# A change to a kernel

A Trainium2 kernel in raw Bass for eight cores. Each change is traced through the code before it is run; then its result is given, and at the end why.

## The inputs

From the reference program:

~~~python
kernel_name = 'mk_seq_preln_d1_jaxref_2048_5c7816'
def setup_inputs(seed: int = 0):
    np.random.seed(seed)
    _w = jnp.asarray
    def _L0_attn_setup():
        import jax, jax.numpy as jnp
        import numpy as np
        B, S, H = (2, 2048, 2048)
        NH, HD = (16, H // 16)
        WINDOW = 1024
        THETA = 10000.0
        EPS = 1e-06
        def rmsnorm(x, w):
            var = jnp.mean(jnp.square(x), axis=-1, keepdims=True)
            return x * jax.lax.rsqrt(var + EPS) * w
        def rope(x, cos, sin):
            d2 = x.shape[-1] // 2
            x1, x2 = (x[..., :d2], x[..., d2:])
            c = cos[None, :, None, :]
            s = sin[None, :, None, :]
            return jnp.concatenate([x1 * c - x2 * s, x2 * c + x1 * s], axis=-1)
        key = jax.random.key(seed)
        k1, k2, k3 = jax.random.split(key, 3)
        sc = 1.0 / np.sqrt(H)
        return {'hidden_states': jax.random.normal(k1, (B, S, H), dtype=jnp.float32), 'Wqkv': jax.random.normal(k2, (H, 3 * H), dtype=jnp.float32) * sc, 'q_norm_w': jnp.ones((H,), dtype=jnp.float32), 'k_norm_w': jnp.ones((H,), dtype=jnp.float32), 'Wo': jax.random.normal(k3, (H, H), dtype=jnp.float32) * sc}
    _L0_attn_in = _L0_attn_setup()
    def _L0_ffn_setup():
        import jax, jax.numpy as jnp
        import numpy as np
        def ternary_quantize(t, threshold, scale):
            return jnp.where(t > threshold, scale, jnp.where(t < -threshold, -scale, 0.0)).astype(t.dtype)
        key = jax.random.key(seed)
        k1, k2, k3 = jax.random.split(key, 3)
        B, S, D = (4, 4096, 2048)
        x = jax.random.normal(k1, (B, S, D), dtype=jnp.float32)
        weight = jax.random.normal(k2, (D, D), dtype=jnp.float32) * 0.02
        rram_variation = jax.random.normal(k3, (D, D), dtype=jnp.float32) * 0.05
        return {'x': x, 'weight': weight, 'rram_variation': rram_variation}
    _L0_ffn_in = _L0_ffn_setup()
    _d = {
        "L0_attn_hidden_states": _L0_attn_in["hidden_states"],
        "L0_attn_Wqkv": _L0_attn_in["Wqkv"],
        "L0_attn_q_norm_w": _L0_attn_in["q_norm_w"],
        "L0_attn_k_norm_w": _L0_attn_in["k_norm_w"],
        "L0_attn_Wo": _L0_attn_in["Wo"],
        "L0_ffn_weight": _L0_ffn_in["weight"],
        "L0_ffn_rram_variation": _L0_ffn_in["rram_variation"],
    }
    _x0 = _d["L0_attn_hidden_states"]
    _d["L0_attn_hidden_states"] = jax.random.normal(jax.random.fold_in(jax.random.key(seed), 1), (1, 8192, 2048), dtype=_x0.dtype)
    del _x0
    return _d
~~~

## The kernel

This version passes the check below. Parts that the changes do not touch are left out, as marked.

~~~python
import numpy as np
import ml_dtypes
import concourse.bass as bass
import concourse.mybir as mybir
from concourse.bass_utils import run_bass_kernel_spmd
F32 = mybir.dt.float32
BF16 = mybir.dt.bfloat16
AF = mybir.ActivationFunctionType
ALU = mybir.AluOpType
bfdt = ml_dtypes.bfloat16
NCORES = 8
S, D = 8192, 2048
NH = 16
NT = 16
NQ = 8
LN_EPS = 1e-5
RMS_EPS = 1e-6
THETA = 10000.0
NEG = -1e30
V0, Q0, K0, V1, V2, V3, END = 0, 16, 48, 112, 128, 144, 160
BLOCKS = ([(8, V0, Q0)] + [(c, Q0 + 8 * c, Q0 + 8 * (c + 1)) for c in range(4)]
          + [(4 + c, K0 + 16 * c, K0 + 16 * (c + 1)) for c in range(4)]
          + [(9, V1, V2), (10, V2, V3), (11, V3, END)])
HEADS = [12, 13, 14, 15, 0, 1, 2, 3, 4, 5, 6, 7, 8, 9, 10, 11]
POS = {h: p for p, h in enumerate(HEADS)}
VLAG = 1
NSTEP = NH * NQ
NPAIR = NSTEP // 2
NFF = 64
NFF_B = 44
NFF_K = 56
FF_LATE = {6: 56, 7: 57, 8: 58, 9: 59, 15: 60, 16: 61, 17: 62, 18: 63}
FF_AT = {}
ROPEQ_AT = {}
def plan():
# ... lines 36 to 41 left out
    for g in range(53, 96):
        if g not in ROPEQ_AT:
            slots += [g] * (2 if g == 64 else 1)
    slots += list(range(97, 109))
    assert len(slots) == NFF_K and sum(g < 96 for g in slots) == NFF_B
# ... lines 47 to 49 left out
def build_nc():
    nc = bass.Bass("TRN2", target_bir_lowering=False)
    x_d = nc.dram_tensor("x_all", [NT * 128, D], F32, kind="ExternalInput").ap()
    wqkv_d = nc.dram_tensor("wqkv", [12, 128, 8192], F32, kind="ExternalInput").ap()
    wo_d = nc.dram_tensor("wo", [4, 128, 8192], F32, kind="ExternalInput").ap()
    wfT_d = nc.dram_tensor("wfT", [4, 128, 8192], F32, kind="ExternalInput").ap()
    rrT_d = nc.dram_tensor("rrT", [4, 128, 8192], F32, kind="ExternalInput").ap()
    qkw_d = nc.dram_tensor("qkw", [128, 2 * NH], F32, kind="ExternalInput").ap()
    cos_d = nc.dram_tensor("cosT", [128, 2048], F32, kind="ExternalInput").ap()
    sin_d = nc.dram_tensor("sinT", [128, 2048], F32, kind="ExternalInput").ap()
    role_d = nc.dram_tensor("role", [1, 1], mybir.dt.int32, kind="ExternalInput").ap()
    mask_d = nc.dram_tensor("mask", [128, 1280], BF16, kind="ExternalInput").ap()
    y_d = nc.dram_tensor("y", [NQ * 128, D], F32, kind="ExternalOutput").ap()
    vhbm = nc.dram_tensor("vhbm", [3, 128, 8192], BF16, kind="Internal").ap()
    qhbm = nc.dram_tensor("qhbm", [NH, 128, 1024], BF16, kind="Internal").ap()
    ffhbm = nc.dram_tensor("ffhbm", [4, 128, 8192], BF16, kind="Internal").ap()
    ident_dram = nc.inline_tensor(np.eye(128, dtype=bfdt), name="ident_c")
    ones_dram = nc.inline_tensor(np.ones((128, 128), dtype=bfdt), name="ones_c")
    bias_np = np.tile(np.array([LN_EPS, RMS_EPS, 128.0 * RMS_EPS], dtype=np.float32)[None, :], (128, 1))
    bias_dram = nc.inline_tensor(bias_np, name="bias_c")
    def sb(name, shape, dtype):
        return nc.alloc_sbuf_tensor(name, shape, dtype).ap()
    RA = sb("RA", [128, 32768], BF16)
    RB = sb("RB", [128, 32768], BF16)
    RC = sb("RC", [128, 16384], BF16)
    RW = sb("RW", [128, 16384], BF16)
# ... lines 76 to 78 left out
    ident = sb("ident", [128, 128], BF16)
    ones = sb("ones", [128, 128], BF16)
    qkw = sb("qkw_s", [128, 2 * NH], F32)
    bias = sb("bias", [128, 3], F32)
    bnst = sb("bnst", [128, 48], F32)
    mv = sb("mv", [128, 4], F32)
    std = sb("std", [128, 2], F32)
    rs = sb("rs", [128, 2], F32)
    nmr = sb("nmr", [128, 2], F32)
    negm = sb("negm", [128, 8], F32)
    rowsum = sb("rowsum", [128, 8], F32)
    rinv = sb("rinv", [128, 8], F32)
    thr = sb("thr", [128, 4], F32)
    role = sb("role_s", [1, 1], mybir.dt.int32)
    ps = nc.alloc_psum_tensor("ps", [128, 4096], F32).ap()
    psb = ps.bitcast(BF16)
    nc.const_aps.register(F32, LN_EPS, bias[:, 0:1])
    nc.const_aps.register(F32, RMS_EPS, bias[:, 1:2])
    nc.const_aps.register(F32, 128.0 * RMS_EPS, bias[:, 2:3])
    RA32, RB32, RC32, RW32 = (r.bitcast(F32) for r in (RA, RB, RC, RW))
    stg32 = stg.bitcast(F32)
    def xslot(t):
        return RB32[:, 2048 * (t % 4):2048 * (t % 4 + 1)]
    def xln(t):
        return RB[:, 16384 + 2048 * (t % 2):16384 + 2048 * (t % 2 + 1)]
    def xlnT(d, tok, n):
        return RA[:, 2048 * d + tok:2048 * d + tok + n]
    def rows(region, width, off, stride, n, m):
        return bass.AP(region.tensor, off, [[width, 128], [stride, n], [1, m]])
    def bank(b):
        return ps[:, 512 * b:512 * (b + 1)]
    def bankb(b, n):
        return psb[:, 1024 * b:1024 * b + n]
    def vbank(g):
        return bank({END - 6: 5, END - 5: 6, END - 4: 5, END - 3: 6, END - 2: 7, END - 1: 7}.get(g, g % 3))
    def wslot(b):
        return RW[:, 8192 * (b % 2):8192 * (b % 2 + 1)]
    def kT(h, tok, n):
        return RB[:, 2048 * h + tok:2048 * h + tok + n]
    def qT(p, tok, n):
        return RC[:, 1024 * p + tok:1024 * p + tok + n]
    def vstg(n):
        return stg[:, 512 * (n % 4):512 * (n % 4 + 1)]
    QACC = [3, 4]
    KACC = [6, 7, 3, 4]
    ONESB = [5, 5, 5, 6, 7, 3]
# ... lines 125 to 133 left out
    def sqs(n):
        return sq[:, 512 * (n % 2):512 * (n % 2 + 1)]
    def fw(k):
        if k < NFF_B // 2:
            return RB32[:, 12288 + 1024 * (k % 2):12288 + 1024 * (k % 2 + 1)]
        return RC32[:, 4096 + 1024 * (k % 2):4096 + 1024 * (k % 2 + 1)]
    def fr(k):
        if k < NFF_B // 2:
            return RB32[:, 14336 + 1024 * (k % 2):14336 + 1024 * (k % 2 + 1)]
        return RC32[:, 6144 + 1024 * (k % 2):6144 + 1024 * (k % 2 + 1)]
    def fo(u):
        if u >= NFF_K:
            return stg[:, 2048 + 512 * (u % 4):2048 + 512 * (u % 4 + 1)]
        return stg[:, 512 * (u % 8):512 * (u % 8 + 1)]
    mask_first, mask_last, mask_all = RW[:, 0:128], RW[:, 128:256], RW[:, 256:1280]
    def sm(n):
        c = 640 + 1152 * (n % 2)
        return RW32[:, c:c + 1152]
    sqb = sq.bitcast(BF16)
    def place(n, l):
        if n % 2 == 0:
            return 8 if l == 4 else l - (l > 4)
        return 0 if l == 4 else l + (l < 4)
    def prob(n):
        if n % 7 == 2:
            return stg[:, 2560:3712]
        if n % 7 == 3:
            return sqb[:, 0:1152]
        o = (5888, 7040, 0, 0, 10752, 11904, 13056)[n % 7]
        return RW[:, o:o + 1152]
    def pT_place(m):
        return (stg, 4096, 0) if m % 2 == 0 else (RW, 16384, 8192)
    def pT_even(m):
        r, w, o = pT_place(m)
        return rows(r, w, o, 256, 8, 128)
    def pT_odd_words(m):
        r, w, o = pT_place(m)
        return rows(stg32 if w == 4096 else RW32, w // 2, (o + 384) // 2, 128, 8, 64)
    def pT_ninth_words(m):
        r, w, o = pT_place(m)
        return rows(stg32 if w == 4096 else RW32, w // 2, (o + 2048) // 2, 192, 2, 64)
    def pT_in(m, u):
        r, w, o = pT_place(m)
        c0, c1 = (0, 128) if u == 0 else (128, 256) if u == 9 else (0, 256)
        return r[:, o + 256 * u + c0:o + 256 * u + c1]
    VBASE = [0, 8192, 24576]
    def vtile(h, t):
        c, o = h // 4, 128 * (h % 4)
        if c == 3:
            return RC[:, 8192 + 512 * t + o:8192 + 512 * t + o + 128]
        return RA[:, VBASE[c] + 512 * t + o:VBASE[c] + 512 * t + o + 128]
    def scores(n):
        return ps[:, 0:1152] if n % 2 == 0 else ps[:, 1408:2560]
    WOB = [24576, 0, 8192, 16384]
    def x2(j, c0, n):
        return RA32[:, 2048 * j + c0:2048 * j + c0 + n]
    def xq(j):
        return stg[:, 2048 * (j % 2):2048 * (j % 2 + 1)]
    def ffw(c, d):
        if c < 2:
            return RW[:, 8192 * c + 512 * d:8192 * c + 512 * (d + 1)]
        return RB[:, 8192 * (c - 2) + 512 * d:8192 * (c - 2) + 512 * (d + 1)]
    def sem(name):
        return nc.alloc_semaphore(name)
    c_in = [sem(f"c_in{i}") for i in range(5)]
    x_in = [sem(f"x_in{i}") for i in range(4)]
    ln_bn, ln_aggr, ln_std, ln_rcp, ln_rs, ln_out = (sem(n) for n in ("ln_bn", "ln_aggr", "ln_std", "ln_rcp", "ln_rs", "ln_out"))
    xt6_pe, xt7_pe, xt6_out, xt7_out = (sem(n) for n in ("xt6_pe", "xt7_pe", "xt6_out", "xt7_out"))
    w_in = [[sem(f"w_in{s}{k}") for k in range(4)] for s in range(2)]
    pj_mm, pj_free = sem("pj_mm"), sem("pj_free")
    v0_spill = [sem(f"v0_spill{i}") for i in range(4)]
    v_spill = [sem(f"v_spill{i}") for i in range(4)]
    rms_acc, hl_out, ones_mm, rms_std, tab = (sem(n) for n in ("rms_acc", "hl_out", "ones_mm", "rms_std", "tab"))
    rms_ln = sem("rms_ln")
    qtab_in = [sem("qtab_in0"), sem("qtab_in1")]
# ... lines 209 to 222 left out
        sem(n) for n in ("even_pe", "odd_pe", "ninth_pe", "even_out", "odd_out", "ninth_out", "pv_mm", "o_out"))
# ... lines 224 to 227 left out
        sem(n) for n in ("wo_mm", "x2_out", "l2_bn", "l2_aggr", "l2_std", "l2_thr", "l2_gt", "xq_out"))
    ff_mm, y_res = sem("ff_mm"), sem("y_res")
    xq_T = [sem("xq_T0"), sem("xq_T1")]
    y_out = [sem("y_out0"), sem("y_out1")]
    with nc.Block() as block:
        @block.sync
        def _(e):
            e.dma_start(out=bias[:], in_=bias_dram.ap()).then_inc(c_in[0], 16)
            e.dma_start(out=role[:], in_=role_d).then_inc(c_in[4], 16)
            e.dma_start(out=xslot(0), in_=x_d[0:128, :]).then_inc(x_in[0], 16)
            e.dma_start(out=ident[:], in_=ident_dram.ap()).then_inc(c_in[1], 16)
            e.dma_start(out=xslot(1), in_=x_d[128:256, :]).then_inc(x_in[1], 16)
            e.dma_start(out=ones[:], in_=ones_dram.ap()).then_inc(c_in[2], 16)
            e.wait_ge(w_in[0][2], 16)
            for t in range(2, NT):
                if t == 4:
                    e.dma_start(out=qkw[:], in_=qkw_d).then_inc(c_in[3], 16)
                if t >= 4:
                    e.wait_ge(ln_out, t - 3)
                e.dma_start(out=xslot(t), in_=x_d[128 * t:128 * (t + 1), :]).then_inc(x_in[t % 4], 16)
            def ff_load(k):
                c, i = divmod(k, 8)
                if k >= 2:
                    e.wait_ge(ff_out, 2 * k - 2)
                e.dma_start(out=fw(k), in_=wfT_d[c][:, 1024 * i:1024 * (i + 1)]).then_inc(fw_in[k % 2], 16)
                e.dma_start(out=fr(k), in_=rrT_d[c][:, 1024 * i:1024 * (i + 1)]).then_inc(fr_in[k % 2], 16)
            e.wait_ge(pj_mm, Q0 + 2)
            ff_load(0)
            e.wait_ge(pj_mm, Q0 + 4)
            ff_load(1)
            for g in range(Q0, V1):
                if g == Q0 + 20:
                    e.dma_start(out=q_rawc, in_=cos_d[:, 1024:2048]).then_inc(qtab_in[0], 16)
                    e.dma_start(out=q_raws, in_=sin_d[:, 1024:2048]).then_inc(qtab_in[1], 16)
                for u in FF_AT.get(g, []):
                    if u % 2 and u // 2 + 2 < NFF_K // 2:
                        if u // 2 + 2 == NFF_B // 2:
                            e.wait_ge(q_spill[1], 16 * 8)
# ... lines 266 to 277 left out
            for g in range(V1, V3):
                c, t = 1 + (g - V1) // 16, g % 16
                if g < V1 + 4:
                    s = slice(512 * t, 512 * (t + 1))
                    e.dma_start(out=k_rawc[:, s], in_=cos_d[:, s]).then_inc(ktab_in[t], 16)
                    e.dma_start(out=k_raws[:, s], in_=sin_d[:, s]).then_inc(ktab_in[t], 16)
                e.wait_ge(pj_free, g + 1)
                e.dma_start(out=vhbm[c][:, 512 * t:512 * (t + 1)], in_=vstg(g)).then_inc(v_spill[g % 4], 16)
            e.wait_ge(pj_mm, V3)
            e.dma_start(out=RW[:, 0:1280], in_=mask_d).then_inc(mask_in, 16)
            e.wait_ge(k_rope, 32)
            e.dma_start(out=rows(RC, 16384, 4096, 1024, 4, 1024),
                        in_=bass.AP(qhbm.tensor, 4 * 131072, [[1024, 128], [131072, 4], [1, 1024]])).then_inc(q_back[0], 16)
            e.wait_ge(pj_mm, END)
            for i in range(4):
                e.wait_ge(v0_spill[i], 16 * 4)
                e.wait_ge(v_spill[i], 16 * 8)
            for c, n in ((0, 4), (1, 18)):
                e.wait_ge(pv_mm, n)
                e.dma_start(out=RA[:, VBASE[c]:VBASE[c] + 8192], in_=vhbm[c]).then_inc(v_back[c], 16)
            e.wait_ge(pv_mm, 32)
            e.dma_start(out=rows(RC, 16384, 8192, 1024, 8, 1024),
                        in_=bass.AP(qhbm.tensor, 8 * 131072, [[1024, 128], [131072, 8], [1, 1024]])).then_inc(q_back[1], 16)
            e.wait_ge(pv_mm, 48)
            e.dma_start(out=RA[:, VBASE[2]:VBASE[2] + 8192], in_=vhbm[2]).then_inc(v_back[2], 16)
            for j in (4, 5):
                e.dma_start(out=x2(j, 0, 2048), in_=x_d[1024 + 128 * j:1152 + 128 * j, :]).then_inc(xr_in[j], 16)
            for c, j0 in ((0, 0), (1, 2), (2, 6)):
                e.wait_ge(pv_mm, 64 + 32 * c)
                for j in (j0, j0 + 1):
                    e.dma_start(out=x2(j, 0, 2048), in_=x_d[1024 + 128 * j:1152 + 128 * j, :]).then_inc(xr_in[j], 16)
            for i in range(2):
                e.wait_ge(ff_spill[i], 16 * 7)
# ... lines 311 to 313 left out
            for j in range(NQ):
                e.wait_ge(xq_out, j + 1)
                e.dma_start_transpose(out=rows(RC, 16384, 128 * j, 1024, 16, 128), in_=xq(j)).then_inc(xq_T[j % 2], 16)
            e.wait_ge(wo_mm, 32)
            e.dma_start(out=RB[:, 0:8192], in_=ffhbm[2]).then_inc(ff_back[2], 16)
# ... lines 319 to 327 left out
        def _(e):
            def w_load(b):
                c, g0, g1 = BLOCKS[b]
                if b >= 2:
                    e.wait_ge(pj_mm, BLOCKS[b - 2][2] + (6 if b == 9 else 0))
                for k in range(4):
                    if b == 10 and k == 3:
                        e.wait_ge(tab, 12)
                        ffl_load(28)
                        ffl_load(29)
                    if (6 <= b <= 8 and k) or b == 10:
                        e.wait_ge(pj_mm, BLOCKS[b - 2][2] + 3 * k + (2 if b == 10 else 0))
                    e.dma_start(out=wslot(b)[:, 2048 * k:2048 * (k + 1)],
                                in_=wqkv_d[c][:, 2048 * k:2048 * (k + 1)]).then_inc(w_in[b % 2][k], 16)
            w_load(0)
            for t in range(NT):
                if t == 10:
                    e.wait_ge(ln_out, 13)
                    w_load(1)
                e.wait_ge(pj_free, t + 1)
                e.dma_start(out=vhbm[0][:, 512 * t:512 * (t + 1)], in_=vstg(t)).then_inc(v0_spill[t % 4], 16)
            def ffl_load(k):
                c, i = divmod(k, 8)
                e.dma_start(out=fw(k), in_=wfT_d[c][:, 1024 * i:1024 * (i + 1)]).then_inc(fwl_in[k % 2], 16)
                e.dma_start(out=fr(k), in_=rrT_d[c][:, 1024 * i:1024 * (i + 1)]).then_inc(frl_in[k % 2], 16)
            def ffl_store(q):
                e.wait_ge(ff_out, 4 * q + 4)
                e.dma_start(out=ffhbm[q // 4][:, 2048 * (q % 4):2048 * (q % 4 + 1)],
                            in_=stg[:, 2048:4096]).then_inc(ffl_spill[q % 2], 16)
            for b in range(2, 11):
                w_load(b)
            e.wait_ge(ff_out, 58)
            ffl_load(30)
            ffl_store(14)
            ffl_load(31)
            w_load(11)
            ffl_store(15)
            def wo_load(c, k):
                e.dma_start(out=RB[:, WOB[c] + 2048 * k:WOB[c] + 2048 * (k + 1)],
                            in_=wo_d[c][:, 2048 * k:2048 * (k + 1)]).then_inc(wo_in[c], 16)
            for n in range(NSTEP):
                e.wait_ge(p_rcp, n + 1)
                e.tensor_scalar(out=prob(n), in0=prob(n), scalar1=rinv[:, n % 8:n % 8 + 1], scalar2=1.0, op0=ALU.mult,
                                op1=ALU.mult).then_inc(p_out, 1)
                if n >= 36 and n % 32 in (4, 8, 12, 16):
                    c = n // 32 - 1
                    e.wait_ge(s_mm, 32 * (c + 1))
                    wo_load(c, n % 32 // 4 - 1)
                if n in (106, 114, 122):
                    k = (n - 106) // 8
                    e.wait_ge(s_mm, 8 * (13 + k))
                    wo_load(3, k)
            e.wait_ge(s_mm, NSTEP)
            wo_load(3, 3)
        @block.tensor
        def _(e):
            e.wait_ge(c_in[1], 16)
            def w_wait(b, k):
                e.wait_ge(w_in[b % 2][k], 16 * (b // 2 + 1))
            def bank_free(g):
                if g >= 3:
                    e.wait_ge(pj_free, g - 2)
            def v_group(b, g, t):
                if g < END - 6:
                    bank_free(g)
                elif g == END - 6:
                    e.wait_ge(rms_std, 6)
                elif g in (END - 4, END - 3):
                    e.wait_ge(pj_free, g - 1)
                elif g == END - 1:
                    e.wait_ge(pj_free, g)
                for d in range(16):
                    if t == 0 and d % 4 == 0:
                        w_wait(b, d // 4)
                    m = e.matmul(vbank(g), xlnT(d, 128 * t, 128), wslot(b)[:, 512 * d:512 * (d + 1)],
                                 start=(d == 0), stop=(d == 15))
                m.then_inc(pj_mm, 1)
            def qk_group(b, g, hh, tok, first):
                bank_free(g)
                for d in range(16):
                    if first and d % 4 == 0:
                        w_wait(b, d // 4)
                    m = e.matmul(bank(g % 3), wslot(b)[:, 512 * d + 128 * hh:512 * d + 128 * (hh + 1)],
                                 xlnT(d, tok, 512), start=(d == 0), stop=(d == 15))
                m.then_inc(pj_mm, 1)
            def sum_rows(n, hl):
                if n == 0:
                    e.wait_ge(c_in[2], 16)
                e.wait_ge(hl_out, 2 * (n + 1))
                if n in (1, 2):
                    e.wait_ge(rms_std, n)
                e.matmul(bank(ONESB[n]), ones[:], hl[0], start=True, stop=False)
                e.matmul(bank(ONESB[n]), ones[:], hl[1], start=False, stop=True).then_inc(ones_mm, 1)
            e.wait_ge(c_in[4], 16)
            has_halo = e.value_load(role[0:1, 0:1])
            def program(halo):
                for t in range(NT + VLAG):
                    if t < NT:
                        e.wait_ge(ln_out, t + 1)
                        for d in range(16):
                            if d == 0 and t >= 1:
                                e.wait_ge(xt6_out, t)
                            if d == 8 and t >= 1:
                                e.wait_ge(xt7_out, t)
                            m = e.transpose(psb[:, 6144 + 128 * d:6144 + 128 * (d + 1)], xln(t)[:, 128 * d:128 * (d + 1)], ident[:])
                            if d == 7:
                                m.then_inc(xt6_pe, 1)
                        m.then_inc(xt7_pe, 1)
                    if t >= VLAG:
                        e.wait_ge(xt6_out, t - VLAG + 1)
                        e.wait_ge(xt7_out, t - VLAG + 1)
                        v_group(0, t - VLAG, t - VLAG)
                for c in range(4):
                    for hh in range(4):
                        for g in range(2):
                            qk_group(1 + c, Q0 + 8 * c + 2 * hh + g, hh, 1024 + 512 * g, hh == 0 and g == 0)
                for c in range(4):
                    for hh in range(4):
                        for g in range(4):
                            n = K0 + 16 * c + 4 * hh + g
                            qk_group(5 + c, n, hh, 512 * g, hh == 0 and g == 0)
                            if n == 49:
                                sum_rows(0, q_hl[0:2])
                            if n == 51:
                                sum_rows(1, q_hl[2:4])
                for c in range(3):
                    for t in range(NT if c < 2 else NT - 4):
                        n = V1 + 16 * c + t
                        v_group(9 + c, n, t)
                        if n in (113, 114):
                            for g in (2 * (n - 113), 2 * (n - 113) + 1):
                                sum_rows(2 + g, k_hl[2 * g:2 * g + 2])
                def q_ap(n):
                    p, j = divmod(n, NQ)
                    return qT(p, 128 * j, 128)
# ... lines 463 to 477 left out
                def s_ready(n):
                    p, j = divmod(n, NQ)
                    if j == 0:
                        e.wait_ge(k_rope, 2 * (p + 1))
                    if n == 32:
                        e.wait_ge(q_back[0], 16)
                    if n == 64:
                        e.wait_ge(q_back[1], 16)
                def s_wide(n):
                    if n % 2:
                        s_ready(n)
                    if n % 2 == 0:
                        s_part(n, 0, 0, 4)
                        s_part(n, -128, 5, 9).then_inc(s_mm, 1)
                    else:
                        s_part(n, 1536, 0, 4)
                        s_part(n, 1408, 5, 9)
                def s_last(n):
                    if n % 2 == 0:
                        s_ready(n)
                        s_part(n, 512, 4, 5)
                    else:
                        s_part(n, 896, 4, 5).then_inc(s_mm, 1)
                e.wait_ge(mask_in, 16)
                e.wait_ge(pj_free, END - 6)
                def wo_part(n, p0, p1):
                    j, c = divmod(n, 4)
                    for p in range(p0, p1):
                        h = HEADS[p]
                        m = e.matmul(bank(n % 4), qT(p, 128 * j, 128), RB[:, WOB[c] + 512 * h:WOB[c] + 512 * (h + 1)],
                                     start=(p == 0), stop=(p == NH - 1))
                    if p1 == NH:
                        m.then_inc(wo_mm, 1)
# ... lines 511 to 524 left out
                def t_tile(col, n, l):
                    b = 128 * place(n, l)
                    return e.transpose(psb[:, col:col + 128], prob(n)[:, b:b + 128], ident[:])
                def t_even(m):
                    e.wait_ge(p_out, 2 * m + 1)
                    if m == 0:
                        e.wait_ge(pj_free, END - 3)
                    else:
                        e.wait_ge(ninth_out, m)
                    for l in range(8):
                        mm = t_tile(5120 + 128 * l, 2 * m, l)
                    mm.then_inc(even_pe, 1)
                def t_ninth(m):
                    e.wait_ge(p_out, 2 * m + 2)
                    e.wait_ge(even_out, m + 1)
                    t_tile(5120, 2 * m, 8)
                    t_tile(5248, 2 * m + 1, 8).then_inc(ninth_pe, 1)
                def t_odd(m):
                    if m == 0:
                        e.wait_ge(pj_free, END - 2)
                    else:
                        e.wait_ge(odd_out, m)
                    for l in range(8):
                        mm = t_tile(6144 + 128 * l, 2 * m + 1, l)
                    mm.then_inc(odd_pe, 1)
                def attention():
# ... lines 551 to 554 left out
                    for k in range(NPAIR + 4):
# ... lines 556 to 568 left out
                        if k >= 4:
                            if k == 4:
                                e.wait_ge(pj_free, END)
                            pv_part(k - 4)
                        if 0 <= k - 2 < NPAIR:
# ... lines 574 to 599 left out
                for c in range(4):
                    for j in range(NQ):
# ... lines 602 to 610 left out
                        for d in range(16):
                            m = e.matmul(bank((n + 4) % 8), qT(d, 128 * j, 128), ffw(c, d), start=(d == 0), stop=(d == 15))
                        m.then_inc(ff_mm, 1)
            with e.If(has_halo == 0):
# ... lines 615 to 618 left out
        def _(e):
            e.wait_ge(c_in[0], 16)
            def v_evac(g):
                e.wait_ge(pj_mm, g + 1)
                if g < Q0 and g >= 4:
                    e.wait_ge(v0_spill[g % 4], 16 * (g // 4))
                if g == V1:
                    e.wait_ge(ff_spill[0], 16 * 7)
                if V1 + 4 <= g < V3:
                    e.wait_ge(v_spill[g % 4], 16 * ((g - V1) // 4))
                dst = vstg(g) if g < V3 else RC[:, 8192 + 512 * (g - V3):8192 + 512 * (g - V3 + 1)]
                e.copy(dst, vbank(g)).then_inc(pj_free, 1)
            for t in range(NT + VLAG + 1):
                if t < NT:
                    e.wait_ge(ln_aggr, t + 1)
                    e.activation(out=std[:, t % 2:t % 2 + 1], in_=mv[:, 2 * (t % 2) + 1:2 * (t % 2) + 2], func=AF.Sqrt,
                                 bias=LN_EPS).then_inc(ln_std, 1)
                if 1 <= t <= NT:
                    e.wait_ge(xt7_pe, t)
                    e.copy(rows(RA, 32768, 2048 * 8 + 128 * (t - 1), 2048, 8, 128),
                           bankb(7, 1024)).then_inc(xt7_out, 1)
                if t < NT:
                    e.wait_ge(ln_rs, t + 1)
                    if t >= 2:
                        e.wait_ge(xt7_pe, t - 1)
                    e.activation(out=xln(t), in_=xslot(t), func=AF.Identity, scale=rs[:, t % 2:t % 2 + 1],
                                 bias=nmr[:, t % 2:t % 2 + 1]).then_inc(ln_out, 1)
                if t >= VLAG + 1:
                    v_evac(t - VLAG - 1)
            def rms_log(n, dst, scale, b):
                e.wait_ge(ones_mm, n + 1)
                e.activation(out=dst, in_=bank(ONESB[n]), func=AF.Ln, scale=scale, bias=b).then_inc(rms_ln, 1)
            def rms_root(n, dst):
                e.wait_ge(rms_ln, n + 1)
                e.activation(out=dst, in_=dst, func=AF.Exp, scale=-0.5).then_inc(rms_std, 1)
            e.wait_ge(c_in[3], 16)
            for g in range(Q0, V1):
                k = g - Q0
                if g < K0:
                    h, tg = k // 2, k % 2
                    dst, wcol = qT(POS[h], 512 * tg, 512), qkw[:, h:h + 1]
                else:
                    h, tg = (g - K0) // 4, (g - K0) % 4
                    dst, wcol = kT(h, 512 * tg, 512), qkw[:, NH + h:NH + h + 1]
                e.wait_ge(pj_mm, g + 1)
                if g == K0 + 32:
                    e.wait_ge(ones_mm, 2)
# ... lines 666 to 672 left out
                if k >= 2:
                    e.wait_ge(rms_acc, k - 1)
                e.activation(out=sqs(k), in_=bank(g % 3), func=AF.Square).then_inc(pj_free, 1)
                if g == 50:
                    rms_log(0, q_root[0], 1.0 / 16.0, 128.0 * RMS_EPS)
# ... lines 678 to 697 left out
            def p_part(i):
                e.wait_ge(s_max, i + 1)
                if i >= 7 and i % 2:
                    e.wait_ge(ninth_pe, (i - 7) // 2 + 1)
                elif i >= 7:
                    e.wait_ge(odd_pe, (i - 7) // 2 + 1)
                if i >= 8:
                    e.wait_ge(p_rcp, i - 7)
                e.activation(out=prob(i), in_=sm(i), func=AF.Exp, scale=-1.0, bias=negm[:, i % 8:i % 8 + 1],
                             accum_out=rowsum[:, i % 8:i % 8 + 1]).then_inc(p_exp, 1)
# ... lines 708 to 710 left out
            for k in range(NPAIR + 4):
# ... lines 712 to 716 left out
                if 0 <= m < NPAIR:
                    e.wait_ge(ninth_pe, m + 1)
                    if m >= 2:
                        e.wait_ge(pv_mm, 2 * m - 2)
                    e.copy(pT_ninth_words(m), ps[:, 2560:2688].rearrange("p (l c) -> p l c", l=2)).then_inc(ninth_out, 1)
                    e.wait_ge(odd_pe, m + 1)
                    e.copy(pT_odd_words(m), ps[:, 3072:3584].rearrange("p (l c) -> p l c", l=8)).then_inc(odd_out, 1)
                if k < NPAIR:
                    p_part(2 * k + 1)
                if k < 2:
                    v_evac(END - 3 + 2 * k)
                if k >= 5 and k % 2:
                    qd = (k - 5) // 2
                    e.wait_ge(pv_mm, 4 * qd + 4)
                    e.copy(qT(qd // 2, 512 * (qd % 2), 512), bank(7)).then_inc(o_out, 1)
            for j in range(NQ):
                e.wait_ge(l2_aggr, j + 1)
                e.activation(out=std[:, j % 2:j % 2 + 1], in_=mv[:, 2 * (j % 2) + 1:2 * (j % 2) + 2], func=AF.Sqrt,
                             bias=LN_EPS).then_inc(l2_std, 1)
        @block.vector
        def _(e):
            for t in range(NT + 1):
                if t < NT:
                    e.wait_ge(x_in[t % 4], 16 * (t // 4 + 1))
                    b0 = 24 * (t % 2)
                    for k in range(4):
                        e.bn_stats(out=bnst[:, b0 + 6 * k:b0 + 6 * (k + 1)],
                                   in_=xslot(t)[:, 512 * k:512 * (k + 1)]).then_inc(ln_bn, 1)
                    e.wait_ge(ln_bn, 4 * (t + 1))
                    if t >= 2:
                        e.wait_ge(ln_rs, t - 1)
                    e.bn_aggr(out=mv[:, 2 * (t % 2):2 * (t % 2) + 2], in_=bnst[:, b0:b0 + 24]).then_inc(ln_aggr, 1)
                if t >= 1:
                    e.wait_ge(xt6_pe, t)
                    e.tensor_copy(out=rows(RA, 32768, 128 * (t - 1), 2048, 8, 128), in_=bankb(6, 1024)).then_inc(xt6_out, 1)
                if t < NT:
                    r, m = rs[:, t % 2:t % 2 + 1], mv[:, 2 * (t % 2):2 * (t % 2) + 1]
                    e.wait_ge(ln_std, t + 1)
                    if t >= 2:
                        e.wait_ge(ln_out, t - 1)
                    e.reciprocal(r, std[:, t % 2:t % 2 + 1]).then_inc(ln_rcp, 1)
                    e.wait_ge(ln_rcp, t + 1)
                    e.scalar_tensor_tensor(nmr[:, t % 2:t % 2 + 1], m, -1.0, r, ALU.mult, ALU.mult).then_inc(ln_rs, 1)
            def ff_unit(u):
                k, c = u // 2, slice(512 * (u % 2), 512 * (u % 2 + 1))
                late = u >= NFF_K
                t = sq.bitcast(BF16) if late else tmp
                if late:
                    e.wait_ge(fwl_in[k % 2], 16 * ((u - NFF_K) // 4 + 1))
                else:
                    e.wait_ge(fw_in[k % 2], 16 * (k // 2 + 1))
                if u >= 1:
                    e.wait_ge(ff_out, u)
                e.tensor_single_scalar(t[:, 0:512], fw(k)[:, c], 0.2, ALU.is_gt).then_inc(ff_gt, 1)
                e.wait_ge(ff_gt, u + 1)
                e.scalar_tensor_tensor(t[:, 512:1024], fw(k)[:, c], -0.2, t[:, 0:512], ALU.is_lt, ALU.subtract).then_inc(ff_lt, 1)
                if late:
                    e.wait_ge(frl_in[k % 2], 16 * ((u - NFF_K) // 4 + 1))
                else:
                    e.wait_ge(fr_in[k % 2], 16 * (k // 2 + 1))
                e.wait_ge(ff_lt, u + 1)
                if u == 0:
                    for i in range(4):
                        e.wait_ge(v0_spill[i], 16 * 4)
                if u == NFF_K:
                    e.wait_ge(ff_spill[1], 16 * 7)
                elif u == NFF_K + 4:
                    e.wait_ge(ffl_spill[0], 16)
                elif u % 4 == 0 and u >= 8:
                    e.wait_ge(ff_spill[u // 4 % 2], 16 * (u // 8))
                e.scalar_tensor_tensor(fo(u), fr(k)[:, c], 1.0 / 0.6, t[:, 512:1024], ALU.mult, ALU.subtract).then_inc(ff_out, 1)
            def split(n, acc, hl):
                e.tensor_copy(out=hl[0], in_=bank(acc)).then_inc(hl_out, 1)
                e.wait_ge(hl_out, 2 * n + 1)
                e.tensor_sub(hl[1], bank(acc), hl[0]).then_inc(hl_out, 1)
            def tables(n, r, rawc, raws, cosr, sinr):
                e.wait_ge(rms_std, n + 1)
                e.tensor_mul(cosr, rawc, r).then_inc(tab, 1)
                e.tensor_mul(sinr, raws, r).then_inc(tab, 1)
            def rope(k, z, cosr, sinr, done):
                e.tensor_mul(tmp[64:128, :], z[0:64, :], sinr[0:64, :]).then_inc(rope_t, 1)
                e.tensor_mul(tmp[0:64, :], z[64:128, :], sinr[64:128, :]).then_inc(rope_t, 1)
                e.wait_ge(rope_t, 2 * k + 2)
                e.tensor_mul(z, z, cosr).then_inc(rope_m, 1)
                e.wait_ge(rope_m, k + 1)
                e.tensor_add(z, z, tmp[:]).then_inc(done, 1)
            nrope = nff = 0
            for g in range(Q0, V1):
                k = g - Q0
                acc = bank(QACC[k % 2]) if g < K0 else bank(KACC[(g - K0) % 4])
                if g == K0:
# ... lines 808 to 810 left out
                    e.wait_ge(hl_out, 4)
                e.wait_ge(pj_free, g + 1)
                if k < 2 or 0 <= g - K0 < 4:
                    e.tensor_copy(out=acc, in_=sqs(k)).then_inc(rms_acc, 1)
# ... lines 815 to 837 left out
            def k_table(n):
                c = slice(512 * n, 512 * (n + 1))
                e.wait_ge(ktab_in[n], 32)
                tables(2 + n, k_root[n], k_rawc[:, c], k_raws[:, c], k_cos[:, c], k_sin[:, c])
# ... lines 842 to 862 left out
            def s_part(i):
                e.wait_ge(s_mm, i + 1)
                if i >= 2:
                    e.wait_ge(p_exp, i - 1)
                e.tensor_scalar(out=sm(i), in0=scores(i), scalar1=-1.0, scalar2=None, op0=ALU.mult, op1=ALU.min,
                                accum_out=negm[:, i % 8:i % 8 + 1]).then_inc(s_max, 1)
            for i in range(4):
                e.wait_ge(v_spill[i], 16 * 8)
            for k in range(NPAIR + 3):
# ... lines 872 to 874 left out
                if m >= 0:
                    e.wait_ge(even_pe, m + 1)
                    if m >= 2:
                        e.wait_ge(pv_mm, 2 * m - 2)
                    e.tensor_copy(out=pT_even(m), in_=bankb(5, 1024).rearrange("p (l c) -> p l c", l=8)).then_inc(even_out, 1)
                if k < NPAIR:
                    s_part(2 * k + 1)
                n = 2 * k - 2
                if 0 <= n < NSTEP:
                    e.wait_ge(p_exp, n + 2)
                    if n >= 8:
                        e.wait_ge(p_out, n - 6)
                    e.reciprocal(rinv[:, n % 8:n % 8 + 2], rowsum[:, n % 8:n % 8 + 2]).then_inc(p_rcp, 2)
            for j in range(NQ):
                b0 = 24 * (j % 2)
                e.wait_ge(xr_in[j], 16)
                for c in range(4):
                    n = 4 * j + c
                    e.wait_ge(wo_mm, n + 1)
                    e.tensor_add(x2(j, 512 * c, 512), bank(n % 4), x2(j, 512 * c, 512)).then_inc(x2_out, 1)
                    e.wait_ge(x2_out, n + 1)
                    e.bn_stats(out=bnst[:, b0 + 6 * c:b0 + 6 * (c + 1)], in_=x2(j, 512 * c, 512)).then_inc(l2_bn, 1)
                mn, va = mv[:, 2 * (j % 2):2 * (j % 2) + 1], std[:, j % 2:j % 2 + 1]
                th, tl = thr[:, 2 * (j % 2):2 * (j % 2) + 1], thr[:, 2 * (j % 2) + 1:2 * (j % 2) + 2]
                e.wait_ge(l2_bn, 4 * (j + 1))
                e.bn_aggr(out=mv[:, 2 * (j % 2):2 * (j % 2) + 2], in_=bnst[:, b0:b0 + 24]).then_inc(l2_aggr, 1)
                e.wait_ge(l2_std, j + 1)
                e.wait_ge(l2_aggr, j + 1)
                e.scalar_tensor_tensor(th, va, 0.33, mn, ALU.mult, ALU.add).then_inc(l2_thr, 1)
                e.scalar_tensor_tensor(tl, va, -0.33, mn, ALU.mult, ALU.add).then_inc(l2_thr, 1)
                e.wait_ge(l2_thr, 2 * (j + 1))
                if j >= 1:
# ... lines 907 to 913 left out
            for n in range(32):
# ... lines 915 to 918 left out
                e.scalar_tensor_tensor(sq[:, 512 * (n % 2):512 * (n % 2 + 1)], bank((n + 4) % 8), -0.3, x2(j, 512 * c, 512),
                                       ALU.mult, ALU.add).then_inc(y_res, 1)
    return nc
_NC_CACHE = {}
def kernel(L0_attn_hidden_states, L0_attn_Wqkv, L0_attn_q_norm_w, L0_attn_k_norm_w,
           L0_attn_Wo, L0_ffn_weight, L0_ffn_rram_variation):
    X = np.ascontiguousarray(np.asarray(L0_attn_hidden_states, dtype=np.float32)
                             .reshape(S, D))
    def blocks(w):
        n = w.shape[1] // 512
        return np.ascontiguousarray(w.reshape(16, 128, n, 512).transpose(2, 1, 0, 3).reshape(n, 128, 8192))
# ... lines 930 to 935 left out
    qkw = np.ascontiguousarray(np.concatenate([qw.reshape(NH, 128).T, kw.reshape(NH, 128).T], axis=1))
# ... lines 937 to 970 left out
~~~

## The check

Each version is built for the chip and then run in the instruction-level simulator with its race detector on. The run must end, and the outputs must be finite and agree with the reference within bounds. A version can fail by a data race, a semaphore race, a deadlock, NaN or inf, wrong values, a read of memory that it has not written, or a refusal by the build. The simulator fills memory that was never written with NaN and refuses most reads of bytes that still belong to an earlier tile.

## Change 1, to the kernel above

~~~diff
--- before.py
+++ after.py
@@ -23,7 +23,11 @@
           + [(9, V1, V2), (10, V2, V3), (11, V3, END)])
 HEADS = [12, 13, 14, 15, 0, 1, 2, 3, 4, 5, 6, 7, 8, 9, 10, 11]
 POS = {h: p for p, h in enumerate(HEADS)}
-VLAG = 1
+V_ORDER = [("T", 0), (0, 0), (0, 1), ("T", 1), (1, 0), (1, 1), (0, 2), (1, 2), ("T", 2), (2, 0), (2, 1), (2, 2), (0, 3), (1, 3), (2, 3),
+           ("T", 3), ("V", 3), ("T", 4), ("V", 4), ("T", 5)]
+for _t in range(6, NT):
+    V_ORDER += [("T", _t), ("V", _t - 1)]
+V_ORDER += [("V", NT - 1)]
 NSTEP = NH * NQ
 NPAIR = NSTEP // 2
 NFF = 64
@@ -98,7 +102,8 @@
     RA32, RB32, RC32, RW32 = (r.bitcast(F32) for r in (RA, RB, RC, RW))
     stg32 = stg.bitcast(F32)
     def xslot(t):
-        return RB32[:, 2048 * (t % 4):2048 * (t % 4 + 1)]
+        o = (0, 2048, 4096, 6144, 10240, 12288, 14336)[t % 7]
+        return RB32[:, o:o + 2048]
     def xln(t):
         return RB[:, 16384 + 2048 * (t % 2):16384 + 2048 * (t % 2 + 1)]
     def xlnT(d, tok, n):
@@ -196,7 +201,8 @@
     def sem(name):
         return nc.alloc_semaphore(name)
     c_in = [sem(f"c_in{i}") for i in range(5)]
-    x_in = [sem(f"x_in{i}") for i in range(4)]
+    x0_in = [sem(f"x0_in{i}") for i in range(4)]
+    x_in = [sem(f"x_in{i}") for i in range(7)]
     ln_bn, ln_aggr, ln_std, ln_rcp, ln_rs, ln_out = (sem(n) for n in ("ln_bn", "ln_aggr", "ln_std", "ln_rcp", "ln_rs", "ln_out"))
     xt6_pe, xt7_pe, xt6_out, xt7_out = (sem(n) for n in ("xt6_pe", "xt7_pe", "xt6_out", "xt7_out"))
     w_in = [[sem(f"w_in{s}{k}") for k in range(4)] for s in range(2)]
@@ -234,17 +240,13 @@
         def _(e):
             e.dma_start(out=bias[:], in_=bias_dram.ap()).then_inc(c_in[0], 16)
             e.dma_start(out=role[:], in_=role_d).then_inc(c_in[4], 16)
-            e.dma_start(out=xslot(0), in_=x_d[0:128, :]).then_inc(x_in[0], 16)
             e.dma_start(out=ident[:], in_=ident_dram.ap()).then_inc(c_in[1], 16)
-            e.dma_start(out=xslot(1), in_=x_d[128:256, :]).then_inc(x_in[1], 16)
+            e.wait_ge(w_in[0][3], 16)
             e.dma_start(out=ones[:], in_=ones_dram.ap()).then_inc(c_in[2], 16)
-            e.wait_ge(w_in[0][2], 16)
-            for t in range(2, NT):
-                if t == 4:
-                    e.dma_start(out=qkw[:], in_=qkw_d).then_inc(c_in[3], 16)
-                if t >= 4:
-                    e.wait_ge(ln_out, t - 3)
-                e.dma_start(out=xslot(t), in_=x_d[128 * t:128 * (t + 1), :]).then_inc(x_in[t % 4], 16)
+            e.dma_start(out=qkw[:], in_=qkw_d).then_inc(c_in[3], 16)
+            for t in range(NT):
+                e.wait_ge(pj_free, t + 1)
+                e.dma_start(out=vhbm[0][:, 512 * t:512 * (t + 1)], in_=vstg(t)).then_inc(v0_spill[t % 4], 16)
             def ff_load(k):
                 c, i = divmod(k, 8)
                 if k >= 2:
@@ -339,13 +341,20 @@
                         e.wait_ge(pj_mm, BLOCKS[b - 2][2] + 3 * k + (2 if b == 10 else 0))
                     e.dma_start(out=wslot(b)[:, 2048 * k:2048 * (k + 1)],
                                 in_=wqkv_d[c][:, 2048 * k:2048 * (k + 1)]).then_inc(w_in[b % 2][k], 16)
-            w_load(0)
-            for t in range(NT):
-                if t == 10:
-                    e.wait_ge(ln_out, 13)
-                    w_load(1)
-                e.wait_ge(pj_free, t + 1)
-                e.dma_start(out=vhbm[0][:, 512 * t:512 * (t + 1)], in_=vstg(t)).then_inc(v0_spill[t % 4], 16)
+            def x_load(t):
+                if t >= 7:
+                    e.wait_ge(ln_out, t - 6)
+                e.dma_start(out=xslot(t), in_=x_d[128 * t:128 * (t + 1), :]).then_inc(x_in[t % 7], 16)
+            for k in range(4):
+                e.dma_start(out=xslot(0)[:, 512 * k:512 * (k + 1)],
+                            in_=x_d[0:128, 512 * k:512 * (k + 1)]).then_inc(x0_in[k], 16)
+            for k in range(4):
+                e.dma_start(out=wslot(0)[:, 2048 * k:2048 * (k + 1)],
+                            in_=wqkv_d[8][:, 2048 * k:2048 * (k + 1)]).then_inc(w_in[0][k], 16)
+                x_load(k + 1)
+            for t in range(5, NT):
+                x_load(t)
+            w_load(1)
             def ffl_load(k):
                 c, i = divmod(k, 8)
                 e.dma_start(out=fw(k), in_=wfT_d[c][:, 1024 * i:1024 * (i + 1)]).then_inc(fwl_in[k % 2], 16)
@@ -381,13 +390,15 @@
             wo_load(3, 3)
         @block.tensor
         def _(e):
-            e.wait_ge(c_in[1], 16)
             def w_wait(b, k):
                 e.wait_ge(w_in[b % 2][k], 16 * (b // 2 + 1))
             def bank_free(g):
                 if g >= 3:
                     e.wait_ge(pj_free, g - 2)
             def v_group(b, g, t):
+                if b == 0:
+                    e.wait_ge(xt6_out, g + 1)
+                    e.wait_ge(xt7_out, g + 1)
                 if g < END - 6:
                     bank_free(g)
                 elif g == END - 6:
@@ -402,6 +413,28 @@
                     m = e.matmul(vbank(g), xlnT(d, 128 * t, 128), wslot(b)[:, 512 * d:512 * (d + 1)],
                                  start=(d == 0), stop=(d == 15))
                 m.then_inc(pj_mm, 1)
+            def x_transpose(i):
+                e.wait_ge(ln_out, i + 1)
+                for d in range(16):
+                    if d == 0 and i >= 1:
+                        e.wait_ge(xt6_out, i)
+                    if d == 8 and i >= 1:
+                        e.wait_ge(xt7_out, i)
+                    m = e.transpose(psb[:, 6144 + 128 * d:6144 + 128 * (d + 1)], xln(i)[:, 128 * d:128 * (d + 1)], ident[:])
+                    if d == 7:
+                        m.then_inc(xt6_pe, 1)
+                m.then_inc(xt7_pe, 1)
+            def v_quarter(i, k):
+                if k == 0:
+                    e.wait_ge(xt6_out, i + 1)
+                if k == 2:
+                    e.wait_ge(xt7_out, i + 1)
+                w_wait(0, k)
+                for d in range(4 * k, 4 * k + 4):
+                    m = e.matmul(bank(i), xlnT(d, 128 * i, 128), wslot(0)[:, 512 * d:512 * (d + 1)],
+                                 start=(d == 0), stop=(d == 15))
+                if k == 3:
+                    m.then_inc(pj_mm, 1)
             def qk_group(b, g, hh, tok, first):
                 bank_free(g)
                 for d in range(16):
@@ -421,22 +454,14 @@
             e.wait_ge(c_in[4], 16)
             has_halo = e.value_load(role[0:1, 0:1])
             def program(halo):
-                for t in range(NT + VLAG):
-                    if t < NT:
-                        e.wait_ge(ln_out, t + 1)
-                        for d in range(16):
-                            if d == 0 and t >= 1:
-                                e.wait_ge(xt6_out, t)
-                            if d == 8 and t >= 1:
-                                e.wait_ge(xt7_out, t)
-                            m = e.transpose(psb[:, 6144 + 128 * d:6144 + 128 * (d + 1)], xln(t)[:, 128 * d:128 * (d + 1)], ident[:])
-                            if d == 7:
-                                m.then_inc(xt6_pe, 1)
-                        m.then_inc(xt7_pe, 1)
-                    if t >= VLAG:
-                        e.wait_ge(xt6_out, t - VLAG + 1)
-                        e.wait_ge(xt7_out, t - VLAG + 1)
-                        v_group(0, t - VLAG, t - VLAG)
+                e.wait_ge(c_in[1], 16)
+                for what, t in V_ORDER:
+                    if what == "T":
+                        x_transpose(t)
+                    elif what == "V":
+                        v_group(0, t, t)
+                    else:
+                        v_quarter(what, t)
                 for c in range(4):
                     for hh in range(4):
                         for g in range(2):
@@ -628,23 +653,31 @@
                     e.wait_ge(v_spill[g % 4], 16 * ((g - V1) // 4))
                 dst = vstg(g) if g < V3 else RC[:, 8192 + 512 * (g - V3):8192 + 512 * (g - V3 + 1)]
                 e.copy(dst, vbank(g)).then_inc(pj_free, 1)
-            for t in range(NT + VLAG + 1):
-                if t < NT:
-                    e.wait_ge(ln_aggr, t + 1)
-                    e.activation(out=std[:, t % 2:t % 2 + 1], in_=mv[:, 2 * (t % 2) + 1:2 * (t % 2) + 2], func=AF.Sqrt,
-                                 bias=LN_EPS).then_inc(ln_std, 1)
-                if 1 <= t <= NT:
-                    e.wait_ge(xt7_pe, t)
-                    e.copy(rows(RA, 32768, 2048 * 8 + 128 * (t - 1), 2048, 8, 128),
-                           bankb(7, 1024)).then_inc(xt7_out, 1)
-                if t < NT:
-                    e.wait_ge(ln_rs, t + 1)
-                    if t >= 2:
-                        e.wait_ge(xt7_pe, t - 1)
-                    e.activation(out=xln(t), in_=xslot(t), func=AF.Identity, scale=rs[:, t % 2:t % 2 + 1],
-                                 bias=nmr[:, t % 2:t % 2 + 1]).then_inc(ln_out, 1)
-                if t >= VLAG + 1:
-                    v_evac(t - VLAG - 1)
+            def ln_root(i):
+                e.wait_ge(ln_aggr, i + 1)
+                e.activation(out=std[:, i % 2:i % 2 + 1], in_=mv[:, 2 * (i % 2) + 1:2 * (i % 2) + 2], func=AF.Sqrt,
+                             bias=LN_EPS).then_inc(ln_std, 1)
+            def ln_apply(i):
+                e.wait_ge(ln_rs, i + 1)
+                if i >= 2:
+                    e.wait_ge(xt7_pe, i - 1)
+                e.activation(out=xln(i), in_=xslot(i), func=AF.Identity, scale=rs[:, i % 2:i % 2 + 1],
+                             bias=nmr[:, i % 2:i % 2 + 1]).then_inc(ln_out, 1)
+            def xt7_evac(i):
+                e.wait_ge(xt7_pe, i + 1)
+                e.copy(rows(RA, 32768, 2048 * 8 + 128 * i, 2048, 8, 128), bankb(7, 1024)).then_inc(xt7_out, 1)
+            for i in range(NT):
+                if 1 <= i <= 4:
+                    xt7_evac(i - 1)
+                ln_root(i)
+                if i >= 5:
+                    xt7_evac(i - 1)
+                ln_apply(i)
+                for g in {3: (0, 1), 4: (2,)}.get(i, (i - 3,) if i >= 6 else ()):
+                    v_evac(g)
+            xt7_evac(NT - 1)
+            for g in range(NT - 3, NT):
+                v_evac(g)
             def rms_log(n, dst, scale, b):
                 e.wait_ge(ones_mm, n + 1)
                 e.activation(out=dst, in_=bank(ONESB[n]), func=AF.Ln, scale=scale, bias=b).then_inc(rms_ln, 1)
@@ -735,28 +768,38 @@
                              bias=LN_EPS).then_inc(l2_std, 1)
         @block.vector
         def _(e):
-            for t in range(NT + 1):
-                if t < NT:
-                    e.wait_ge(x_in[t % 4], 16 * (t // 4 + 1))
-                    b0 = 24 * (t % 2)
-                    for k in range(4):
-                        e.bn_stats(out=bnst[:, b0 + 6 * k:b0 + 6 * (k + 1)],
-                                   in_=xslot(t)[:, 512 * k:512 * (k + 1)]).then_inc(ln_bn, 1)
-                    e.wait_ge(ln_bn, 4 * (t + 1))
-                    if t >= 2:
-                        e.wait_ge(ln_rs, t - 1)
-                    e.bn_aggr(out=mv[:, 2 * (t % 2):2 * (t % 2) + 2], in_=bnst[:, b0:b0 + 24]).then_inc(ln_aggr, 1)
-                if t >= 1:
-                    e.wait_ge(xt6_pe, t)
-                    e.tensor_copy(out=rows(RA, 32768, 128 * (t - 1), 2048, 8, 128), in_=bankb(6, 1024)).then_inc(xt6_out, 1)
-                if t < NT:
-                    r, m = rs[:, t % 2:t % 2 + 1], mv[:, 2 * (t % 2):2 * (t % 2) + 1]
-                    e.wait_ge(ln_std, t + 1)
-                    if t >= 2:
-                        e.wait_ge(ln_out, t - 1)
-                    e.reciprocal(r, std[:, t % 2:t % 2 + 1]).then_inc(ln_rcp, 1)
-                    e.wait_ge(ln_rcp, t + 1)
-                    e.scalar_tensor_tensor(nmr[:, t % 2:t % 2 + 1], m, -1.0, r, ALU.mult, ALU.mult).then_inc(ln_rs, 1)
+            def ln_stats(i):
+                b0 = 24 * (i % 2)
+                if i >= 1:
+                    e.wait_ge(x_in[i % 7], 16 * ((i - (i % 7 == 0)) // 7 + (i % 7 > 0)))
+                for k in range(4):
+                    if i == 0:
+                        e.wait_ge(x0_in[k], 16)
+                    e.bn_stats(out=bnst[:, b0 + 6 * k:b0 + 6 * (k + 1)],
+                               in_=xslot(i)[:, 512 * k:512 * (k + 1)]).then_inc(ln_bn, 1)
+                e.wait_ge(ln_bn, 4 * (i + 1))
+                if i >= 2:
+                    e.wait_ge(ln_rs, i - 1)
+                e.bn_aggr(out=mv[:, 2 * (i % 2):2 * (i % 2) + 2], in_=bnst[:, b0:b0 + 24]).then_inc(ln_aggr, 1)
+            def ln_scales(i):
+                r, m = rs[:, i % 2:i % 2 + 1], mv[:, 2 * (i % 2):2 * (i % 2) + 1]
+                e.wait_ge(ln_std, i + 1)
+                if i >= 2:
+                    e.wait_ge(ln_out, i - 1)
+                e.reciprocal(r, std[:, i % 2:i % 2 + 1]).then_inc(ln_rcp, 1)
+                e.wait_ge(ln_rcp, i + 1)
+                e.scalar_tensor_tensor(nmr[:, i % 2:i % 2 + 1], m, -1.0, r, ALU.mult, ALU.mult).then_inc(ln_rs, 1)
+            def xt6_evac(i):
+                e.wait_ge(xt6_pe, i + 1)
+                e.tensor_copy(out=rows(RA, 32768, 128 * i, 2048, 8, 128), in_=bankb(6, 1024)).then_inc(xt6_out, 1)
+            for i in range(NT):
+                if 1 <= i <= 4:
+                    xt6_evac(i - 1)
+                ln_stats(i)
+                if i >= 5:
+                    xt6_evac(i - 1)
+                ln_scales(i)
+            xt6_evac(NT - 1)
             def ff_unit(u):
                 k, c = u // 2, slice(512 * (u % 2), 512 * (u % 2 + 1))
                 late = u >= NFF_K
~~~

### Trace

1. The diff, hunk by hunk.
 - `VLAG` goes; `V_ORDER` lists the steps of the tensor queue.
 - `xslot` goes from four slots to seven in RB32.
 - `x_in` becomes seven semaphores; `x0_in` (four) is new, for tile 0.
 - Sync: the x loads leave; a wait on `w_in[0][3]`, `ones`, `qkw` and the vhbm[0] spills stay or arrive.
 - GpSimd: `x_load`, four quarter loads of tile 0, four of weight block 0, each followed by one of tiles 1 to 4, then tiles 5 to 15, `w_load(1)`.
 - Tensor: `v_group` waits on xt6_out/xt7_out for block 0; new `x_transpose`, `v_quarter`; the first loop walks `V_ORDER`; the wait on `c_in[1]` moves into `program`.
 - Scalar: the loop becomes `ln_root`, `ln_apply`, `xt7_evac`, `v_evac` in a new order.
 - Vector: the loop becomes `ln_stats`, `ln_scales`, `xt6_evac`, with new x_in counts.

2. `V_ORDER`: T0, quarters (0,0),(0,1), T1, (1,0),(1,1), (0,2),(1,2), T2, (2,0..2), (0,3),(1,3),(2,3), T3, V3, T4, V4, T5, then T6, V5, ... T15, V14, V15. Each of groups 0, 1, 2 gets k=0..3 in order; groups 3 to 15 each get one V, V5 at t=6. Could pj_mm count out of order? The k==3 increments come as 0, 1, 2, then 3 on. It counts groups in order.

3. PSUM. Quarters use `bank(i)`, i=0..2, which equals `vbank(g)` = g%3 there. Three groups are open at once, but in three banks; the Trainium skill's PSUM page has a first matmul clear bits only over its own bank, so no group clears another's bits. The transposes go to columns 6144 on of psb, banks 6 and 7. `v_group` 3 waits pj_free >= 1 before reusing bank 0. The banks hold.

4. Slots: do the seven overlap anything? `xslot` offsets in fp32 columns are 0, 2048, 4096, 6144, 10240, 12288, 14336, each 2048 long; the last ends at 16384, the width of RB32. `xln` takes bf16 16384 to 20480, fp32 8192 to 10240, the hole. `fw(0)` at 12288 and `fr(0)` at 14336 share slots 5 and 6, but `e.wait_ge(pj_mm, Q0 + 2)` precedes `ff_load(0)`: at 18 every V group has ended, so every transpose and `ln_out` before it. `fw(1)` waits for 20. That reuse is ordered.

5. Overwriting a slot: `x_load(t)` for t >= 7 waits `ln_out >= t - 6`. t=7: 1, so tile 0 has been applied; t=14: 8, tile 7 applied; t=15: 9, tile 8. The bn_stats of the old tile precede its apply through ln_aggr, ln_std and ln_rs. The write-after-read side is covered.

6. The read side: is each load awaited by its first reader? For tile 0, `e.wait_ge(x0_in[k], 16)` stands before each quarter's bn_stats, and the four loads increment their own semaphores. For i >= 1 the line is `e.wait_ge(x_in[i % 7], 16 * ((i - (i % 7 == 0)) // 7 + (i % 7 > 0)))`.
 - i=1: (1-0)//7 + 1 = 1, wait 16. Its DMA is the first on x_in[1].
 - i=6: 0+1, wait 16.
 - i=8: 1+1 = 2, wait 32, the second on x_in[1]. i=13: 1+1, wait 32. i=15: 2+1, wait 48, the third.
 - i=7: (7-1)//7 + 0 = 0. The wait is `x_in[0] >= 0`, which is true at once.
 - i=14: (14-1)//7 + 0 = 1, wait 16.
 On x_in[0], tile 0 adds nothing (it uses x0_in), so tile 7 brings it to 16 and tile 14 to 32. The counts needed are 16 and 32; the code waits for 0 and 16. Both are one load short.

7. Does another chain order tile 7's DMA before its reads? The DMA is issued by GpSimd after ln_out >= 1 and signals only x_in[0]. `ln_stats(7)` on Vector comes after `ln_scales(6)` and `xt6_evac(5)`, whose waits concern tiles 5 and 6. `x_in[6]` for tile 6 and `x_in[1]` for tile 8 are other DMAs, and Vector waits for tile 8's load only in `ln_stats(8)`, after its reads of tile 7. `ln_apply(7)` on Scalar waits ln_rs >= 8, which comes from Vector itself. No printed wait on x_in[0] is met by tile 7 until `ln_stats(14)`. So `bn_stats` reads `xslot(7)`, fp32 columns 0 to 2047, unordered with the DMA write of x_d rows 896 to 1023; `ln_apply(7)` reads them so too. If the DMA happens to land early the values are right, but the pair is unordered on every schedule.

8. Tile 14: the wait for 16 can be met by tile 7's load alone, while `x_load(14)` is issued after ln_out >= 8. `bn_stats` of tile 14 then races with the write of rows 1792 to 1919 in the same way. That place comes seven tiles later.

9. Deadlock before tile 7? Scalar i=2 needs xt7_pe >= 2 (T1), which follows quarters (0,0),(0,1); these need `w_in[0][0]`, `w_in[0][1]` and xt6_out >= 1, from Vector at i=1 after `ln_scales(0)`. Scalar i=3: `xt7_evac(2)` needs T2, after (0,2),(1,2), which need xt7_out 1 and 2, given at i=1 and i=2. Then `v_evac(0)`, `v_evac(1)` need (0,3),(1,3): these follow T2 and (2,2), whose xt7_out >= 3 is given just before. Scalar i=4: T3 needs ln_out 4, given before the evacuations at i=3. V3 needs pj_free 1 and both evacuations of tile 3. T4 needs ln_out 5; V4 pj_free 2; T6 ln_out 7; V5 pj_free 3, given at i=4. In the middle, V9 needs pj_free 7, given by `v_evac(6)` at i=9. At the end T15 needs ln_out 16, V13 pj_free 11 given at i=13, and groups 13 to 15 are evacuated after `xt7_evac(15)`. Everything proceeds.

10. The small buffers. `bnst` half i%2 is rewritten by `ln_stats(i)` after `ln_scales(i-1)`, which waited ln_std >= i, itself behind ln_aggr. `mv` is rewritten behind `ln_rs >= i - 1`. `xln(i)` is rewritten behind `xt7_pe >= i - 1`. `std` is rewritten by `ln_root(i)` after ln_rs >= i. These are ordered. The vstg spills wait pj_free, and `v_evac(4)` waits v0_spill[0] >= 16, now from sync. `qkw` and `ones` are still awaited through c_in[3] and c_in[2].

11. Weight block 0: each `w_in[0][k]` gets 16 and `w_wait(0, k)` waits 16. `w_load(1)` uses the other slot and no wait is needed for its first use. Parts of attention, kernel, plan, pv_part and s_part are left out, but no fault rests there.

12. Weighing: the zero count for tile 7 is met first and leaves a DMA write into `xslot(7)` unordered with the Vector and Scalar reads on every schedule. Tile 14's short count follows later. Wrong statistics or stale values would be a consequence. The forecast is a data race on RB at tile 7.

Verdict before the run: it fails with a data race (chance of passing: 3 in 100).

### Result

The version failed with a data race.

~~~text
RaceCondition: Single-core race (core 0)
READ(RB) without proper synchronization with prior op WRITE(RB) that updates x_in0 to 16, but this READ only waited on x_in0 >= 0. The prior op is SDMA packets on SWDGE queue 0 (qPoolDynamic) engines 0,1,2,3,4,5,6,7,8,9,10,11,12,13,14,15 (#14 on engine 0).
Prior Instruction I-436 :  PL DMACopy out=[dt.float32@RB_set:[[16384, 128], [1, 2048]]] in=[dt.float32@x_all_set+1835008:[[2048, 128], [1, 2048]]] queue=qPoolDynamic mode=Copy oob_is_err=True cce_op=AluOpType.bypass single_packet=False ant_dge_precooked=False  update:S[x_in0]+=16
Current Instruction I-17210 : DVE BNStats out=[dt.float32@bnst_set+24:[[48, 128], [1, 6]]] in=[dt.float32@RB_set:[[16384, 128], [1, 512]]]  update:S[ln_bn]++1
~~~

## Trying a fix

Step 6 found this fault. I-436, with source offset 1835008 = 896 * 2048, is tile 7's load bringing x_in0 to 16; the BNStats I-17210 waited for x_in0 >= 0. The repair must require 16 for tile 7 and 32 for tile 14, leaving other counts unchanged.

~~~diff
--- before.py
+++ after.py
@@ -772,5 +772,5 @@
                 b0 = 24 * (i % 2)
                 if i >= 1:
-                    e.wait_ge(x_in[i % 7], 16 * ((i - (i % 7 == 0)) // 7 + (i % 7 > 0)))
+                    e.wait_ge(x_in[i % 7], 16 * (i // 7 + (i % 7 > 0)))
                 for k in range(4):
                     if i == 0:
~~~

Tiles 7 and 14 now wait for 16 and 32, exactly what their loads supply; every other tile keeps its count. Scalar's reads follow through ln_rs. Tile 14's load follows ln_out >= 8, hence tile 7's wait, so no increment on x_in0 races. No new deadlock arises, since each awaited load depends only on earlier tiles. The remaining risk is a second fault in the reordered queues or left-out lines. Chance of passing: 93 in 100.

The patched version passed the check.

The run confirms that the corrected counts remove the reported race and that no further fault shows in the simulator; the patched version was not run on a chip. The patch cures the fault. Vector now really waits for the loads of tiles 7 and 14, with no more order than their data needs. The seven slots, the quarter loads and the new tensor order all stay, and the printed code shows no other place to mend.

## Why change 1 failed

The deciding rule is the one on the Trainium skill's DMA page: a load's data has landed only when its full 16 has arrived. A chip would be harmed: `bn_stats` could take tile 0's leftover bytes. Before the change tile 0 was counted in the ring as well: each tile signalled `x_in[t % 4]` and Vector waited for `16 * (t // 4 + 1)`, so the threshold at every reuse included that slot's newest load.

The trace in hindsight. Step 6 decided it, by evaluating the wait at the first two uses of `x_in[0]`. Step 7 then closed the other routes by which Vector could have been ordered behind tile 7's load.

One remark in step 7 was too narrow: `ln_scales(6)` also waits for `ln_out >= 5`, which concerns tile 4, not only tiles 5 and 6. That wait orders nothing behind tile 7's load.

Step 8's second place, tile 14, was not reached by the failing run; the patched version mends it with the same line.

To carry over. When one load of a ring is moved to semaphores of its own, recount the ring's waits by hand at the first and second reuse of that slot; a threshold of zero at a first read means the load is not awaited at all.
